# A change to a kernel

A Trainium2 kernel in raw Bass. Each change is traced through the code before it is run; then its result is given, and at the end why.

## The inputs

From the reference program:

~~~python
kernel_name = 'mk_prb_d1_jaxref_r4_306c30'
_drawn_inputs = setup_inputs
def setup_inputs(seed: int=0):
    np.random.seed(seed)
    _w = jnp.asarray
    def _L0_attn_setup():
        import jax, jax.numpy as jnp
        import numpy as np
        import math
        NH, NKV, D = (32, 8, 128)
        def _alibi_slopes(n):
            cp2 = 2 ** math.floor(math.log2(n))
            base = 2.0 ** (-8.0 / cp2)
            slopes = base ** np.arange(1, cp2 + 1, dtype=np.float32)
            if cp2 != n:
                extra_base = 2.0 ** (-4.0 / cp2)
                extra = extra_base ** np.arange(1, 1 + 2 * (n - cp2), 2, dtype=np.float32)
                slopes = np.concatenate([slopes, extra])
            return slopes.astype(np.float32)
        key = jax.random.key(seed)
        k1, k2, k3 = jax.random.split(key, 3)
        B, S, H = (4, 256, 1024)
        qkv_out = NH * D + 2 * NKV * D
        return {'hidden_states': jax.random.normal(k1, (B, S, H), jnp.float32) * 0.02, 'w_qkv': jax.random.normal(k2, (H, qkv_out), jnp.float32) * 0.02, 'w_o': jax.random.normal(k3, (NH * D, H), jnp.float32) * 0.02}
    _L0_attn_in = _L0_attn_setup()
    def _L0_ffn_setup():
        import jax, jax.numpy as jnp
        import numpy as np
        RANKS = (8, 16, 32, 64)
        TOPK = 1
        SCALING = 1.0 / 4
        key = jax.random.key(seed)
        ks = jax.random.split(key, 7)
        D_IN, D_OUT, MAX_R, N_RANKS = (1024, 1024, 64, len(RANKS))
        B_, S_ = (4, 512)
        return {'hidden_states': jax.random.normal(ks[0], (B_, S_, D_IN), jnp.float32), 'W': jax.random.normal(ks[1], (D_OUT, D_IN), jnp.float32) * 0.02, 'b': jax.random.normal(ks[2], (D_OUT,), jnp.float32) * 0.02, 'A': jax.random.normal(ks[3], (MAX_R, D_IN), jnp.float32) * 0.02, 'B': jnp.zeros((D_OUT, MAX_R), jnp.float32) + jax.random.normal(ks[4], (D_OUT, MAX_R), jnp.float32) * 0.02, 'gate_w': jax.random.normal(ks[5], (N_RANKS, D_IN), jnp.float32) * 0.02, 'gate_b': jax.random.normal(ks[6], (N_RANKS,), jnp.float32) * 0.02}
    _L0_ffn_in = _L0_ffn_setup()
    _d = {'L0_attn_hidden_states': _L0_attn_in['hidden_states'], 'L0_attn_w_qkv': _L0_attn_in['w_qkv'], 'L0_attn_w_o': _L0_attn_in['w_o'], 'L0_ffn_W': _L0_ffn_in['W'], 'L0_ffn_b': _L0_ffn_in['b'], 'L0_ffn_A': _L0_ffn_in['A'], 'L0_ffn_B': _L0_ffn_in['B'], 'L0_ffn_gate_w': _L0_ffn_in['gate_w'], 'L0_ffn_gate_b': _L0_ffn_in['gate_b']}
    _x0 = _d['L0_attn_hidden_states']
    _d['L0_attn_hidden_states'] = jax.random.normal(jax.random.fold_in(jax.random.key(seed), 1), (4, 512, 1024), dtype=_x0.dtype)
    del _x0
    return _d
def setup_inputs(seed=0):
    import zlib
    import numpy as np
    out = dict(_drawn_inputs(seed))
    spreads = {}
    factors = {'L0_ffn_b': 3.562, 'L0_ffn_gate_b': 25.518}
    for name, (base, spread) in spreads.items():
        noise = np.random.default_rng([zlib.crc32(name.encode()), seed]).standard_normal(out[name].shape)
        drawn = base * np.exp(spread * noise) if base else spread * noise
        out[name] = jnp.asarray(drawn.astype(out[name].dtype))
    for name, factor in factors.items():
        out[name] = (out[name] * factor).astype(out[name].dtype)
    return out
~~~

## The kernel

This version passes the check below. Parts that the changes do not touch are left out, as marked.

~~~python
from contextlib import ExitStack
import numpy as np
import concourse.bass as bass
from concourse import mybir
ALU = mybir.AluOpType
ACT = mybir.ActivationFunctionType
AX = mybir.AxisListType
F32 = mybir.dt.float32
F32R = mybir.dt.float32r
P = 128
HIDDEN = 1024
HEADS = 32
KV_HEADS = 8
G = HEADS // KV_HEADS
D = 128
BATCH = 4
SEQ = 512
# ... lines 18 to 26 left out
PAIRS = BATCH // 2
TT = 8
KT = 4
QT = SEQ // P
# ... lines 31 to 33 left out
MATRICES = 7
VALUES, KEYS, FFN, Q0, Q1, Q2, Q3 = range(MATRICES)
QUERIES = {Q0: 0, Q1: 1, Q2: 2, Q3: 3}
STEPS = 7
STARTS = (0, 1, 3)
LAST = Q3
TOTAL = PAIRS * MATRICES * STEPS
UNITS = BATCH * HEADS
SETS = UNITS // G
# ... lines 43 to 50 stand in the diff
        def at(name, offset, shape, dt=F32):
            return nc.alloc_sbuf_tensor_at(name, shape, dt, offset=base + offset)
        def sem(name):
            return ctx.enter_context(nc.semaphore(name))
        K = 1024
        x_hi = at("x_hi", 0, [P, STEPS, KT, SEQ], F32R)
        x_lo = at("x_lo", 56 * K, [P, STEPS, KT, SEQ], F32R)
        x_raw = at("x_raw", 56 * K, [P, STEPS, KT, SEQ])
        w_hi = at("w_hi", 112 * K, [P, 3, 1024], F32R)
        w_lo = at("w_lo", 124 * K, [P, 3, 1024], F32R)
        raw = [at(f"raw{i}", (136 + 8 * i) * K, [P, KT * 512]) for i in range(4)]
        res_a = at("res_a", 168 * K, [P, 4, 512])
        res_b = at("res_b", 176 * K, [P, 4, 512])
        res_hi = at("res_hi", 184 * K, [P, 4, 512], F32R)
        lora_hi = at("lora_hi", 184 * K, [P, HIDDEN], F32R)
        lora_lo = at("lora_lo", 188 * K, [P, HIDDEN], F32R)
        lora_raw = at("lora_raw", 176 * K, [P, HIDDEN])
        rows = at("rows", 16 * K, [P, TT, HIDDEN])
        ag_raw = at("ag_raw", 192 * K, [P, 8 * AG])
        ag_hi = at("ag_hi", 192 * K + 2176, [P, 8 * AG], F32R)
        ag_lo = at("ag_lo", 192 * K + 4352, [P, 8 * AG], F32R)
        ag_rows = at("ag_rows", 192 * K + 6528, [P, 1024])
        ag_out = at("ag_out", 192 * K + 10624, [P, TT, AG])
        u_mask = at("u_mask", 192 * K, [P, TT, R])
        u_hi = at("u_hi", 192 * K + 2176, [P, 1024], F32R)
# ... lines 76 to 84 stand in the diff
        moments = at("moments", rest + 640, [P, TT, 2])
        rstd = at("rstd", rest + 704, [P, TT])
# ... lines 87 to 95 left out
        row_inv = at("row_inv", rest + 1632, [P, QT])
        d_mask = at("d_mask", rest + 1664, [P, QT, R])
# ... lines 98 to 104 stand in the diff
        pt_hi = at("pt_hi", 66 * K, [P, NP], F32R)
        pt_lo = at("pt_lo", 71 * K, [P, NP], F32R)
        wo = at("wo", 76 * K, [P, STEPS, 2, 1024], F32R)
# ... lines 108 to 119 stand in the diff
        score_bank = {3: ps_c[:, :], 2: ps_b[:, 0:3 * P], 0: ps_a[:, 0:P], 1: ps_a[:, P:3 * P]}
        t_banks = [(ps_t0, 0, 512), (ps_t1, 512, 512), (ps_o, 1024, 256)]
# ... lines 122 to 144 left out
        s_bank = sem("s_bank")
# ... lines 146 to 171 left out
        s_u_hi = sem("s_u_hi")
        s_u_lo = sem("s_u_lo")
# ... lines 174 to 185 stand in the diff
        s_exp = sem("s_exp")
        s_inv = sem("s_inv")
# ... lines 188 to 192 left out
        s_at_raw = sem("s_at_raw")
# ... lines 194 to 196 left out
        s_fill = sem("s_fill")
# ... lines 198 to 200 left out
        def number(pr, m, st):
            return (pr * MATRICES + m) * STEPS + st
# ... lines 203 to 226 left out
        WEIGHT = (0, 1, 0, 3, 2, 1, 3)
        SUM = {2: 3, 3: 1, 4: 2, 5: 4}
# ... lines 229 to 235 left out
        def unit(n):
            pr, rest_ = n // (2 * HEADS), n % (2 * HEADS)
            g, b, h = rest_ // (2 * G), rest_ // G % 2, rest_ % G
            return pr, g, b, h
        def fills(n):
            s, c = (n - 1) // G - 1, (n - 1) % G
            if s < 0 or s >= SETS:
                return []
            return [(s, part // STEPS, part % STEPS) for part in SHARES[c]]
        def shaped(n):
            s, c = n // G - 1, n % G
            if c == 0:
                return ([], [(s, 0)]) if 0 <= s < SETS else ([], [])
            if not 0 <= s < SETS:
                return [], []
            return {1: ([(s, 1), (s, 2), (s, 3)], [(s, 4), (s, 5), (s, 6)]),
# ... lines 252 to 271 stand in the diff
            sp.dma_start(ident[:, :], consts[:, SEQ:SEQ + P]).then_inc(s_ident, 16)
            def tokens(pr, t):
                if pr:
                    sp.wait_ge(s_bank, 4 * (number(pr - 1, LAST, t + 2) + 1))
                for j in range(2):
                    sp.dma_start(rows[:, 2 * t + j, :],
                                 x[bass.ds((pr * 2 + j) * SEQ + t * P, P), :]).then_inc(s_rows[2 * t + j], 16)
            def weights(pr, m, i, st):
# ... lines 280 to 295 stand in the diff
            tokens(0, 2)
            tokens(0, 3)
            for i in range(1, 4):
                weights(0, 0, i, None)
            for pr in range(PAIRS):
# ... lines 301 to 311 stand in the diff
                        sp.wait_ge(s_w_lo, split(number(pr, m, 2), 1))
# ... lines 313 to 320 stand in the diff
                        sp.wait_ge(s_w_lo, split(number(pr, m, 4), 1))
                        sp.dma_start(raw[2][:, :], w_all[follow, 2]).then_inc(s_raw[2], 16)
                        if m == LAST:
                            tokens(pr + 1, 1)
                        sp.wait_ge(s_w_lo, split(number(pr, m, 5), 1))
                        sp.dma_start(raw[1][:, :], w_all[follow, 1]).then_inc(s_raw[1], 16)
                        if m == LAST:
                            tokens(pr + 1, 2)
                        sp.wait_ge(s_w_lo, split(number(pr, m, 6), 1))
# ... lines 330 to 350 stand in the diff
            def results(n):
                for b in range(2):
                    last = SETS // PAIRS - 2 + b
                    if n == G * (last + 2) + 3:
                        for t in range(QT):
                            sp.wait_ge(s_acc, PARTS * last + (STEPS if t % 2 == 0 else PARTS))
                            store_out(0, b, t)
                    if n == G * (last + 2) + 4:
                        for t in range(QT):
                            tt = b * QT + t
                            sp.wait_ge(s_out[tt], 16)
                            sp.dma_start(acc[:, tt, :], acc_s[bass.ds((TT + tt) * P, P), :]).then_inc(s_acc_in[tt], 16)
            sp.wait_ge(s_bank, 4 * (number(PAIRS - 1, LAST, 2) + 1))
            for n in range(UNITS):
# ... lines 365 to 374 left out
                sp.dma_start(q[:, n % 2].bitcast(F32), qk_s[pr * 2 + b, g * G + h]).then_inc(s_q[n % 2], 16)
                if h == 0:
                    if n >= 2 * G:
                        sp.wait_ge(s_o, n - G)
# ... lines 379 to 382 left out
            for t in range(2 * QT):
                sp.wait_ge(s_acc, PARTS * (SETS - 2 + t // QT) + (STEPS if t % 2 == 0 else PARTS))
                store_out(PAIRS - 1, t // QT, t % QT)
            for tt in range(TT):
                sp.wait_ge(s_out[tt], 16 * PAIRS)
        @block.gpsimd
        def _(pool):
            pool.dma_start(gbias[:, :], gate_b.partition_broadcast(P)).then_inc(s_const, 16)
            pool.dma_start(slopes[:, :], consts[:, SEQ + P:SEQ + P + HEADS]).then_inc(s_const, 16)
            pool.dma_start(lora_raw[0:LK, :], w_lora).then_inc(s_lora_raw, 16)
            def differences(pr, t):
                i, mine = pr * QT + t, slice(t * P, (t + 1) * P)
# ... lines 395 to 398 left out
                nc.gpsimd.tensor_tensor(t3, b22, t3, ALU.subtract).then_inc(s_t, 1)
                nc.gpsimd.tensor_tensor(t2, b22, t1, ALU.subtract).then_inc(s_t, 1)
                if pr and t == 0:
                    pool.wait_ge(s_bank, 4 * number(pr, VALUES, 0))
                pool.wait_ge(s_x_raw, 3 * i + 3)
                pool.wait_ge(s_t, 3 * i + 2)
                nc.gpsimd.tensor_tensor(t4, b21, t2, ALU.subtract).then_inc(s_t, 1)
            differences(0, 0)
            def store(m, pr, i, j, level, source, signal):
# ... lines 408 to 412 left out
                    return
# ... lines 414 to 428 stand in the diff
            for pr in range(PAIRS):
                for m in range(MATRICES):
# ... lines 431 to 439 left out
                    if m == FFN:
# ... lines 441 to 449 left out
                        pool.wait_ge(s_drain_v, drained(number(pr, m, 1), 3)[1])
# ... lines 451 to 453 left out
                        pool.wait_ge(s_drain_v, drained(number(pr, m, 4), 3)[1])
                        pool.dma_start(block_of(acc_s, pr, 1, 1), res_a[:, :, :]).then_inc(s_store_a, 16)
                        pool.wait_ge(s_drain_v, drained(number(pr, m, 5), 3)[1])
# ... lines 457 to 459 left out
                        pool.wait_ge(s_drain_v, drained(number(pr, m, 6), 3)[1])
                        pool.dma_start(block_of(acc_s, pr, 1, 0), res_b[:, :, :]).then_inc(s_store_b, 16)
# ... lines 462 to 468 stand in the diff
                        store(m, pr, i, j, 1, res[:, :, :], signal)
# ... lines 470 to 476 stand in the diff
                    store(m, pr, 1, 0, 1, res_b[:, :, :], s_store_b)
                    if m == LAST and pr + 1 < PAIRS:
                        differences(pr + 1, 0)
            def out_sum(s, tile, k):
                b11, b21, b12, b22 = at_blocks(s, tile)
                to = op_raw[:, tile * STEPS + k]
                first, second = {3: (b12, b11), 2: (b22, op_raw[:, tile * STEPS + 3]), 4: (b22, b12),
                                 6: (b21, op_raw[:, tile * STEPS + 2])}[k]
                if s:
                    pool.wait_ge(s_fill, PARTS * (s - 1) + tile * STEPS + k + 1)
                if k in (2, 6):
                    pool.wait_ge(s_op_sum, len(OUT_SUMS) * s + OUT_SUMS.index((tile, {2: 3, 6: 2}[k])) + 1)
                nc.gpsimd.tensor_tensor(to, first, second, ALU.subtract).then_inc(s_op_sum, 1)
            def out_low(s, part):
                if s:
                    pool.wait_ge(s_fill, PARTS * (s - 1) + part + 1)
# ... lines 493 to 501 stand in the diff
                        out_sum(s, tile, k)
                if at_once:
                    pool.wait_ge(s_at_raw, G * (s + 1))
                    for tile, k in OUT_SUMS[2:4]:
                        out_sum(s, tile, k)
                for part in at_once:
                    out_low(*part)
                if at_once:
                    out_sum(s, *OUT_SUMS[4])
                if c == 2 and later:
                    for tile, k in OUT_SUMS[5:8]:
# ... lines 513 to 518 stand in the diff
                (st_hi, st_lo), (mv_hi, mv_lo) = st, mv
                pe.matmul(to, st_hi, mv_hi, start=start, stop=False, skip_group_check=True)
                pe.matmul(to, st_hi, mv_lo, start=False, stop=False, skip_group_check=True)
                return pe.matmul(to, st_lo, mv_hi, start=False, stop=stop, skip_group_check=True)
            def operand(n, kt, s):
                _, m, st = place(n)
                slot, at_ = (2 * n + kt // 2) % 3, 512 * (kt % 2)
                if m in (VALUES, FFN):
                    mine, whole = slice(s * P, (s + 1) * P), slice(at_, at_ + 512)
                    return ((x_hi[:, st, kt, mine], x_lo[:, st, kt, mine]),
                            (w_hi[:, slot, whole], w_lo[:, slot, whole]))
                mine = slice(at_ + s * P, at_ + (s + 1) * P)
                return ((w_hi[:, slot, mine], w_lo[:, slot, mine]),
# ... lines 532 to 537 left out
            def lora(to, s, half, operands):
                mine, cols = slice(s * P, (s + 1) * P), slice(half * 512, (half + 1) * 512)
# ... lines 540 to 544 left out
            def step(pr, m, st):
# ... lines 546 to 550 left out
                for kt in range(KT):
# ... lines 552 to 557 left out
                    for s in range(4):
# ... lines 559 to 571 left out
                        if kt == KT - 1:
                            last.then_inc(s_bank, 1)
            def turn(pr, t):
                for c, bank in enumerate(turned(pr, t)):
# ... lines 576 to 578 left out
                    if t == 0 and pr:
                        pe.wait_ge(*drained(number(pr, VALUES, 0) - 2, c))
                    if t == 1 and pr:
                        pe.wait_ge(*drained(number(pr, VALUES, 0) - 1, c))
# ... lines 583 to 590 left out
            def first_tile(pr, t):
# ... lines 592 to 602 left out
                last.then_inc(s_bank, 1)
# ... lines 604 to 611 left out
            def between(pr, m, st):
                n = number(pr, m, st)
                one, two, three = (bank_of(n + 1, s) for s in range(3))
# ... lines 615 to 674 left out
            def transposes(n):
                pe.wait_ge(s_probs, n + 1)
                for (to, _, _), blocks in zip(t_banks, (
                        [(0, i) for i in range(4)], [(1, 1), (1, 2), (1, 3), (3, 3)], [(2, 2), (2, 3)])):
                    if to is ps_o and n:
                        pe.wait_ge(s_at_raw, n)
                    for c, (j, i) in enumerate(blocks):
                        last = pe.transpose(to[:, c * P:(c + 1) * P],
                                            probs[:, n % 2, OFF[i] + j * P:OFF[i] + (j + 1) * P], ident[:, :])
                    last.then_inc(s_pt, 1)
            def attend(n):
                s = n // G
                if n % G == 0:
                    pe.wait_ge(s_v[s % 2], 16 * (s // 2 + 1))
                pe.wait_ge(s_pt_lo, 3 * n + 3)
                for j in (0, 1, 3, 2):
                    width, tile = SEQ - j * P, slice(j * P, (j + 1) * P)
                    last = product(ps_o[:, j * P:SEQ], (v[:, s % 2, 0, tile], v[:, s % 2, 1, tile]),
                                   (pt_hi[:, TOFF[j]:TOFF[j] + width], pt_lo[:, TOFF[j]:TOFF[j] + width]),
                                   j == 0, j == 2)
                last.then_inc(s_o, 1)
            def fill_in(s, tile, k):
# ... lines 697 to 703 stand in the diff
                for kt in range(2):
                    cols = slice(kt * 512, (kt + 1) * 512)
                    last = product(fill[f % 2][:, :], (op_hi[:, part, kt, :], op_lo[:, part, kt, :]),
                                   (wo[:, k, 0, cols], wo[:, k, 1, cols]), kt == 0 and k in STARTS, kt == 1)
                last.then_inc(s_fill, 1)
            pe.wait_ge(s_ident, 16)
            turn(0, 0)
            for pr in range(PAIRS):
                first_step(pr)
                for m in range(MATRICES):
                    for st in range(1 if m == VALUES else 0, STEPS):
                        after_between(pr, m, st)
                        step(pr, m, st)
            for n in (TOTAL - 2, TOTAL - 1):
# ... lines 718 to 734 left out
        def _(act):
            def high(to, source, signal):
                nc.scalar.activation(to, source, ACT.Copy).then_inc(signal, 1)
            def weights(n, half):
# ... lines 739 to 742 left out
                if before >= 0:
                    if before % 2:
                        act.wait_ge(s_bank, 4 * (before // 2 + 1))
                    else:
                        act.wait_ge(s_first, before // 2 + 1)
                if half == 0:
                    if st in SUM:
                        act.wait_ge(s_sum, sums(pr, m) + SUM[st])
                    else:
                        act.wait_ge(s_raw[WEIGHT[st]], loaded(pr, m, st))
                high(w_hi[:, (2 * n + half) % 3, :], raw[WEIGHT[st]][:, half * 1024:(half + 1) * 1024], s_w_hi)
            def deviation(pr, t):
                act.wait_ge(s_var, pr * QT + t + 1)
                two = slice(2 * t, 2 * t + 2)
                nc.scalar.activation(root[:, two], root[:, two], ACT.Sqrt).then_inc(s_std, 1)
# ... lines 758 to 763 left out
            def turned_tile(pr, t):
                i, mine = pr * QT + t, slice(t * P, (t + 1) * P)
# ... lines 766 to 771 left out
            def second_tile(pr, t):
                i, mine = pr * QT + t, slice(t * P, (t + 1) * P)
# ... lines 774 to 788 left out
            def leave(n):
# ... lines 790 to 792 left out
                if st in (0, 2, 3):
# ... lines 794 to 798 left out
                    for s in range(4):
                        act.wait_ge(s_bank, 4 * n + s + 1)
                        high(res[:, s, :], bank_of(n, s)[:, :], s_drain_a)
                    return
                i = {1: 0, 4: 1, 5: 2, 6: 3}[st]
                if st == 6:
                    act.wait_ge(s_store_h, stores_h(pr, m, 3))
                    act.wait_ge(s_res_lo, 3 * plain(pr, m) + 3)
                    for s in range(4):
                        act.wait_ge(s_bank, 4 * n + s + 1)
# ... lines 809 to 848 left out
            def transposed(n):
                for i, (ps, to, width) in enumerate(t_banks):
                    act.wait_ge(s_pt, 3 * n + i + 1)
                    high(pt_hi[:, to:to + width], ps[:, 0:width], s_pt_hi)
# ... lines 853 to 858 left out
            def outputs(n):
                s = n // G
# ... lines 861 to 867 stand in the diff
                    tile = probs[:, n % 2, OFF[i]:OFF[i] + (i + 1) * P]
                    last = nc.scalar.activation(tile, tile, ACT.Copy, scale=row_inv[:, i:i + 1])
                last.then_inc(s_probs, 1)
            def out_high(s, part):
                k = part % STEPS
                if s:
                    act.wait_ge(s_fill, PARTS * (s - 1) + part + 1)
                if k in (0, 1, 5):
                    act.wait_ge(s_at_raw, G * s + (2 if k == 0 else G))
# ... lines 877 to 891 stand in the diff
            turned_tile(0, 0)
            normalised(0, 1)
# ... lines 894 to 897 left out
            for pr in range(PAIRS):
                operands(pr)
                for m in range(MATRICES):
                    for st in range(STEPS):
                        n = number(pr, m, st)
                        weights(n + 1, 0)
                        later_operand(pr, m, st, 0)
                        if m or st:
# ... lines 906 to 918 stand in the diff
                if 2 <= n < UNITS + 2:
                    outputs(n - 2)
                for part in at_once:
                    out_high(*part)
# ... lines 923 to 928 left out
                        exponential(n, c)
                for part in later:
# ... lines 931 to 940 stand in the diff
                dve.wait_ge(s_link, links[0])
            def low(to, source, high, signal):
                nc.vector.tensor_tensor(to, source, high.bitcast(F32), ALU.subtract).then_inc(signal, 1)
            def weights(n, half):
                if n >= TOTAL:
                    return
                dve.wait_ge(s_w_hi, split(n, half))
                low(w_lo[:, (2 * n + half) % 3, :], raw[WEIGHT[place(n)[2]]][:, half * 1024:(half + 1) * 1024],
                    w_hi[:, (2 * n + half) % 3, :], s_w_lo)
            def deviation(pr, t):
# ... lines 951 to 959 left out
                two = slice(2 * t, 2 * t + 2)
                nc.vector.tensor_scalar(root[:, two], moments[:, two, 1], EPS, None, ALU.add).then_inc(s_var, 1)
            def reciprocals(pr, t):
                i = pr * QT + t
                two = slice(2 * t, 2 * t + 2)
# ... lines 965 to 972 left out
            def turned_tile(pr, t):
                i, mine = pr * QT + t, slice(t * P, (t + 1) * P)
                b11 = in_tiles(turned(pr, t)[0])
                dve.wait_ge(s_x_raw, 3 * i + 1)
                nc.vector.tensor_tensor(x_raw[:, 3, :, mine], x_raw[:, 4, :, mine], b11, ALU.subtract).then_inc(s_t1, 1)
                dve.wait_ge(s_x0_hi, i + 1)
                low(x_lo[:, 0, :, mine], b11, x_hi[:, 0, :, mine], s_x0_lo)
            def second_tile(pr, t):
                i, mine = pr * QT + t, slice(t * P, (t + 1) * P)
# ... lines 982 to 992 left out
            def later_operand(pr, m, st, half):
# ... lines 994 to 996 left out
                part = slice(2 * half, 2 * half + 2)
                low(x_lo[:, st + 1, part, :], x_raw[:, st + 1, part, :], x_hi[:, st + 1, part, :], s_x_lo)
            def weight_sums(pr, m, st):
                a11, a12, a21, a22 = (r[:, :] for r in raw)
                g = pr * MATRICES + m
                if st == 0:
                    dve.wait_ge(s_raw[2], 16 * (g + 1))
                    dve.wait_ge(s_raw[3], 16 * (2 * g + 1))
                    nc.vector.tensor_tensor(a22, a21, a22, ALU.add).then_inc(s_sum, 1)
                    dve.wait_ge(s_sum, sums(pr, m) + 1)
                    nc.vector.tensor_tensor(a21, a11, a21, ALU.subtract).then_inc(s_sum, 1)
                    dve.wait_ge(s_w_lo, split(number(pr, m, 0), 1))
                    dve.wait_ge(s_sum, sums(pr, m) + 2)
                    nc.vector.tensor_tensor(a11, a22, a11, ALU.subtract).then_inc(s_sum, 1)
                if st == 1:
                    dve.wait_ge(s_w_lo, split(number(pr, m, 1), 1))
                    dve.wait_ge(s_sum, sums(pr, m) + 3)
                    nc.vector.tensor_tensor(a12, a12, a11, ALU.subtract).then_inc(s_sum, 1)
            def add(res, n, s):
                dve.wait_ge(s_bank, 4 * n + s + 1)
                nc.vector.tensor_tensor(res[:, s, :], bank_of(n, s)[:, :], res[:, s, :], ALU.add).then_inc(s_drain_v, 1)
            def leave(n):
# ... lines 1019 to 1035 left out
                if st == 6:
                    dve.wait_ge(s_store_b, stores_r(pr, m, 1))
                    for s in range(4):
                        dve.wait_ge(s_last_hi, 4 * plain(pr, m) + s + 1)
                        low(res_b[:, s, :], bank_of(n, s)[:, :], res_hi[:, s, :], s_drain_v)
# ... lines 1041 to 1103 left out
            def gate_scores():
# ... lines 1105 to 1108 left out
                nc.vector.tensor_tensor(d, z, gate_col[:, 0].unsqueeze(2).to_broadcast([P, TT, E]),
                                        ALU.subtract).then_inc(s_gate, 1)
# ... lines 1111 to 1121 left out
            def gate_masks():
# ... lines 1123 to 1136 left out
                nc.vector.tensor_tensor(d_mask[:, :, :], u_mask[:, 0:QT, :], u_mask[:, QT:TT, :],
                                        ALU.subtract).then_inc(s_u, 1)
# ... lines 1139 to 1141 left out
            def maxima(n):
                pr, g, b, h = unit(n)
                dve.wait_ge(s_bias, (pr * KV_HEADS + g) * G + h + 1)
                if n >= 2:
                    dve.wait_ge(s_pt, 3 * (n - 1))
                for c, i in enumerate((3, 2, 0, 1)):
                    if i != 1:
                        dve.wait_ge(s_scores, 3 * n + c + 1)
                    nc.vector.tensor_tensor_reduce(
                        out=probs[:, n % 2, OFF[i]:OFF[i] + (i + 1) * P], in0=score_bank[i],
                        in1=bias[:, h, SEQ - (i + 1) * P:SEQ], scale=-SCALE, scalar=3e38,
                        op0=ALU.add, op1=ALU.min, accum_out=neg_max[:, i:i + 1]).then_inc(s_neg_max, 1)
# ... lines 1154 to 1161 left out
            def transposed(n):
                for i, (ps, to, width) in enumerate(t_banks):
                    dve.wait_ge(s_pt_hi, 3 * n + i + 1)
                    low(pt_lo[:, to:to + width], ps[:, 0:width], pt_hi[:, to:to + width], s_pt_lo)
            def add_fill(s, tile, k):
                pr, _, b, _ = unit(s * G)
                f = PARTS * s + tile * STEPS + k
                half, second = {0: (0, 0), 1: (0, 0), 2: (0, 1), 3: (1, 1), 4: (1, 1), 5: (0, 1), 6: (1, 0)}[k]
                tt = b * QT + 2 * second + tile
                dve.wait_ge(s_acc_in[tt], 16 * (pr + 1))
                dve.wait_ge(s_fill, f + 1)
                before = f - {1: 1, 4: 1, 5: 3}.get(k, 7)
                if before >= 0:
# ... lines 1175 to 1195 stand in the diff
            reciprocals(0, 1)
            turned_tile(0, 0)
# ... lines 1198 to 1201 left out
            for pr in range(PAIRS):
                operands(pr)
                for m in range(MATRICES):
                    for st in range(STEPS):
                        n = number(pr, m, st)
# ... lines 1207 to 1212 left out
                        if m or st:
# ... lines 1214 to 1228 stand in the diff
                if 1 <= n < UNITS:
                    maxima(n)
# ... lines 1231 to 1233 left out
                    transposed(n - 1)
                if n < UNITS:
# ... lines 1236 to 1241 stand in the diff
    dist = np.where(rel >= 0, np.sqrt(np.maximum(rel, 0).astype(np.float32)), np.float32(MASKED))
    slopes = np.float32(2.0 ** (-8.0 / HEADS)) ** np.arange(1, HEADS + 1, dtype=np.float32)
# ... lines 1244 to 1247 left out
def kernel(L0_attn_hidden_states, L0_attn_w_qkv, L0_attn_w_o, L0_ffn_W, L0_ffn_b, L0_ffn_A, L0_ffn_B,
# ... lines 1249 to 1254 left out
    matrices = {VALUES: w_qkv[:, 5], KEYS: w_qkv[:, 4], FFN: np.asarray(L0_ffn_W).T,
# ... lines 1256 to 1272 left out
~~~

## The check

Each version is built for the chip and then run in the instruction-level simulator with its race detector on. The run must end, and the outputs must be finite and agree with the reference within bounds. A version can fail by a data race, a semaphore race, a deadlock, NaN or inf, wrong values, a read of memory that it has not written, or a refusal by the build. The simulator fills memory that was never written with NaN and refuses most reads of bytes that still belong to an earlier tile.

## Change 1, to the kernel above

~~~diff
--- before.py
+++ after.py
@@ -43,8 +43,8 @@
 PARTS = 2 * STEPS
 SHARES = (range(0, 4), range(4, 7), range(7, 11), range(11, 14))
 OUT_SUMS = ((0, 3), (1, 3), (0, 2), (0, 6), (0, 4), (1, 2), (1, 6), (1, 4))
-OUT_SPLITS = (0, 1, 6, 3, 4, 2, 5)
-CHUNKS = KV_HEADS * 2
+OUT_SPLITS = {3: (0, 1), 4: (2, 3), 5: (4, 5), 6: (6,)}
+GROUPS = SETS // 2
 def block_program(nc, x, w_all, w_o, w_ag, w_lora, gate_b, consts, out):
     with ExitStack() as ctx:
         base = 16512
@@ -76,9 +76,6 @@
         u_lo = at("u_lo", 192 * K + 6528, [P, 1024], F32R)
         d_hi = at("d_hi", 192 * K, [P, 512], F32R)
         d_lo = at("d_lo", 192 * K + 10624, [P, 512], F32R)
-        wp_raw = at("wp_raw", 192 * K, [P, 4, 512])
-        wp_hi = at("wp_hi", 200 * K, [P, 512], F32R)
-        wp_lo = at("wp_lo", 202 * K, [P, 512], F32R)
         rest = 192 * K + 12800
         ident = at("ident", rest, [P, P])
         stats = at("stats", rest + 512, [P, 2, 2, 6])
@@ -98,7 +95,8 @@
         q = at("q", 0, [P, 2, 2, SEQ], F32R)
         k = at("k", 8 * K, [P, 2, 2, SEQ], F32R)
         v = at("v", 16 * K, [P, 2, 2, SEQ], F32R)
-        at_raw = [at(f"at_raw{i}", (24, 42)[i] * K, [P, G, SEQ]) for i in range(2)]
+        wo_raw = [at(f"wo_raw{i}", (24, 28, 42, 46)[i] * K, [P, 1024]) for i in range(4)]
+        at_raw = [[at(f"at_raw{i}{j}", ((160, 164), (168, 50))[i][j] * K, [P, 2, SEQ]) for j in range(2)] for i in range(2)]
         dist = at("dist", 32 * K, [P, SEQ])
         bias = at("bias", 34 * K, [P, G, SEQ])
         probs = at("probs", 56 * K, [P, 2, NP])
@@ -108,12 +106,12 @@
         op_hi = at("op_hi", 132 * K, [P, PARTS, 2, P], F32R)
         op_lo = at("op_lo", 146 * K, [P, PARTS, 2, P], F32R)
         op_raw = at("op_raw", 146 * K, [P, PARTS, 2, P])
+        wo_sum = at("wo_sum", 76 * K, [P, STEPS, 2, 1024])
         acc = at("acc", 172 * K, [P, TT, HIDDEN])
         qk_s = nc.dram_tensor("qk_s", (BATCH, HEADS + KV_HEADS, P, 2, SEQ), F32).ap()
         v_s = nc.dram_tensor("v_s", (BATCH, KV_HEADS, P, 2, QT, D), F32).ap()
         acc_s = nc.dram_tensor("acc_s", (TOKENS, HIDDEN), F32).ap()
         lora_s = nc.dram_tensor("lora_s", (2, LK, HIDDEN), F32).ap()
-        wo_s = nc.dram_tensor("wo_s", (KV_HEADS, STEPS, P, 2, 1024), F32).ap()
         banks = [ctx.enter_context(nc.psum_tensor(f"ps{i}", [P, 512], F32)) for i in range(8)]
         ps_c, ps_b, ps_a, ps_t0, ps_t1, ps_o = banks[0:6]
         fill = banks[6:8]
@@ -174,12 +172,10 @@
         s_q = [sem(f"s_q{i}") for i in range(2)]
         s_k = [sem(f"s_k{i}") for i in range(2)]
         s_v = [sem(f"s_v{i}") for i in range(2)]
-        s_wp_raw = sem("s_wp_raw")
-        s_wp_hi = sem("s_wp_hi")
-        s_wp_lo = sem("s_wp_lo")
-        s_wp_sum = sem("s_wp_sum")
-        s_wp_store = sem("s_wp_store")
-        s_wo = [sem(f"s_wo{i}") for i in range(STEPS)]
+        s_wo_raw = [sem(f"s_wo_raw{i}") for i in range(4)]
+        s_wo_sum = sem("s_wo_sum")
+        s_wo_hi = sem("s_wo_hi")
+        s_wo_lo = sem("s_wo_lo")
         s_bias = sem("s_bias")
         s_scores = sem("s_scores")
         s_neg_max = sem("s_neg_max")
@@ -252,20 +248,31 @@
                     2: ([], [(s, i) for i in range(7, 11)]),
                     3: ([], [(s, i) for i in range(11, 14)])}[c]
         def at_blocks(s, tile):
-            raw_ = at_raw[s % 2]
+            one, two = at_raw[s % 2]
             first, second = slice(tile * P, (tile + 1) * P), slice((tile + 2) * P, (tile + 3) * P)
-            return raw_[:, 0:2, first], raw_[:, 2:4, first], raw_[:, 0:2, second], raw_[:, 2:4, second]
+            return one[:, :, first], two[:, :, first], one[:, :, second], two[:, :, second]
         def op_source(s, part):
             tile, k = part // STEPS, part % STEPS
             b11, b21, _, b22 = at_blocks(s, tile)
             return {0: b11, 1: b21, 5: b22}.get(k, op_raw[:, part])
-        def splits(pr, m, st):
-            if m not in QUERIES:
+        def out_splits(n):
+            if n < G:
+                return [(0, i) for i in OUT_SPLITS[3 + n]]
+            group = (n - 2 * G) // (2 * G) + 1
+            since = n - (2 * group - 1) * G
+            if not 0 < group < GROUPS:
                 return []
-            first = 2 * ((pr * G + QUERIES[m]) * STEPS + st)
-            return [(i // STEPS, i % STEPS) for i in (first, first + 1)]
-        def landed(s, k):
-            return s_wo[k], 16 * (s // 2 + 1)
+            return [(group, i) for i in OUT_SPLITS.get(since, ())]
+        def out_sums_in(n):
+            return [(group, step) for group, i in out_splits(n) for step in {0: (4,), 2: (2, 5), 3: (3,)}.get(i, ())]
+        WO_SUMS = (4, 2, 5, 3)
+        def summed(group, step):
+            return len(WO_SUMS) * group + WO_SUMS.index(step) + 1
+        def used(group, step):
+            return PARTS * (2 * group - 1) + STEPS + step + 1
+        def wo_source(step):
+            return {0: wo_raw[0][:, :], 1: wo_raw[1][:, :], 6: wo_raw[3][:, :], 4: wo_raw[2][:, :],
+                    5: wo_raw[1][:, :]}.get(step, wo_sum[:, step, 1])
         block = ctx.enter_context(nc.Block())
         @block.sync
         def _(sp):
@@ -280,16 +287,6 @@
                 if st is not None:
                     sp.wait_ge(s_w_lo, split(number(pr, m, 0) + st, 1))
                 sp.dma_start(raw[i][:, :], w_all[m, i]).then_inc(s_raw[i], 16)
-            def chunk(pr, m, i):
-                c = 2 * (pr * G + QUERIES[m]) + i
-                if m == Q0 and i == 0:
-                    sp.wait_ge(s_bank, 4 * number(pr, FFN, 6) + 4)
-                if c:
-                    sp.wait_ge(s_wp_lo, STEPS * c)
-                for half in range(2):
-                    head = c // 2 * G + 2 * half + c % 2
-                    sp.dma_start(wp_raw[:, half::2, :],
-                                 w_o[bass.ds(head * P, P), :].rearrange("p (j c) -> p j c", j=2)).then_inc(s_wp_raw, 16)
             tokens(0, 0)
             tokens(0, 1)
             weights(0, 0, 0, None)
@@ -301,11 +298,7 @@
                 for m in range(MATRICES):
                     if m == VALUES:
                         sp.wait_ge(s_xt, 2 * TT * (pr + 1))
-                        if pr:
-                            sp.wait_ge(s_wp_store, 32 * CHUNKS // 2 * STEPS)
                         sp.dma_start(ag_raw[:, :], w_ag).then_inc(s_ag_raw, 16)
-                    if m in QUERIES:
-                        chunk(pr, m, 0)
                     follow = None if pr == PAIRS - 1 and m == MATRICES - 1 else (m + 1) % MATRICES
                     if follow is not None:
                         sp.wait_ge(s_sum, sums(pr, m) + 4)
@@ -313,8 +306,6 @@
                         sp.dma_start(raw[0][:, :], w_all[follow, 0]).then_inc(s_raw[0], 16)
                     sp.wait_ge(s_w_lo, split(number(pr, m, 3), 1))
                     sp.dma_start(raw[3][:, :], w_all[m, 3]).then_inc(s_raw[3], 16)
-                    if m in QUERIES:
-                        chunk(pr, m, 1)
                     if m == LAST and follow is not None:
                         tokens(pr + 1, 0)
                     if follow is not None:
@@ -330,21 +321,31 @@
                         sp.dma_start(raw[3][:, :], w_all[follow, 3]).then_inc(s_raw[3], 16)
                         if m == LAST:
                             tokens(pr + 1, 3)
+            def out_block(group, i):
+                half, pair = i // 2, i % 2
+                head = group % KV_HEADS * G + 2 * pair
+                sp.dma_start(wo_raw[i][:, :].rearrange("p (h c) -> p h c", h=2),
+                             w_o[bass.ds(head * P, 2 * P), half * 512:(half + 1) * 512].rearrange("(h p) c -> p h c", p=P)
+                             ).then_inc(s_wo_raw[i], 16)
             def out_weights(n):
-                if n == 2:
+                if n == 0:
+                    sp.wait_ge(s_bank, 4 * (number(PAIRS - 1, LAST, 5) + 1))
+                    for i in range(3):
+                        out_block(0, i)
+                if n == 1:
                     sp.wait_ge(s_bank, 4 * TOTAL)
-                    sp.wait_ge(s_wp_store, 32 * CHUNKS * STEPS)
-                    for i in range(STEPS):
-                        sp.dma_start(wo[:, i].bitcast(F32), wo_s[0, i]).then_inc(s_wo[i], 16)
+                    out_block(0, 3)
                     sp.wait_ge(s_store_h, stores_h(2, VALUES, 0))
                     sp.wait_ge(s_store_a, stores_r(2, VALUES, 0))
                     sp.wait_ge(s_store_b, stores_r(2, VALUES, 0))
                     for tt in range(TT):
                         sp.dma_start(acc[:, tt, :], acc_s[bass.ds(tt * P, P), :]).then_inc(s_acc_in[tt], 16)
-                for s, tile, i in fills(n - 2):
-                    if s % 2 and tile and s + 1 < SETS:
-                        sp.wait_ge(s_fill, PARTS * s + STEPS + i + 1)
-                        sp.dma_start(wo[:, i].bitcast(F32), wo_s[(s + 1) // 2 % KV_HEADS, i]).then_inc(s_wo[i], 16)
+                group = n // (2 * G)
+                if n % (2 * G) == G + 1 and group + 1 < GROUPS:
+                    sp.wait_ge(s_wo_lo, STEPS * (group + 1))
+                    sp.wait_ge(s_wo_sum, len(WO_SUMS) * (group + 1))
+                    for i in range(4):
+                        out_block(group + 1, i)
             def store_out(pr, b, t):
                 tt = b * QT + t
                 sp.dma_start(out[bass.ds((pr * TT + tt) * P, P), :], acc[:, tt, :]).then_inc(s_out[tt], 16)
@@ -414,15 +415,6 @@
                 first = (HEADS if m == KEYS else 8 * QUERIES[m]) + 4 * i
                 pool.dma_start(qk_s[b, first:first + 4, :, level, :].rearrange("h p c -> p h c"),
                                source).then_inc(signal, 16)
-            def store_splits(pr, m, first, end):
-                for st in range(first, end):
-                    for c, i in splits(pr, m, st):
-                        k, count = OUT_SPLITS[i], STEPS * c + i + 1
-                        mine = slice(c % 2 * 512, c % 2 * 512 + 512)
-                        pool.wait_ge(s_wp_hi, count)
-                        pool.dma_start(wo_s[c // 2, k, :, 0, mine], wp_hi[:, :].bitcast(F32)).then_inc(s_wp_store, 16)
-                        pool.wait_ge(s_wp_lo, count)
-                        pool.dma_start(wo_s[c // 2, k, :, 1, mine], wp_lo[:, :].bitcast(F32)).then_inc(s_wp_store, 16)
             def block_of(dram, pr, i, j):
                 b = pr * 2 + j
                 return dram[bass.ds(b * SEQ, SEQ), i * 512:(i + 1) * 512].rearrange("(t p) c -> p t c", p=P)
@@ -462,7 +454,6 @@
                         continue
                     for c, (i, j, res, signal) in enumerate(((0, 0, res_a, s_store_a), (1, 1, res_a, s_store_a),
                                                              (0, 1, res_b, s_store_b))):
-                        store_splits(pr, m, (0, 2, 5)[c], (2, 5, 6)[c])
                         pool.wait_ge(s_res_hi, lo + c + 1)
                         store(m, pr, i, j, 0, res_hi[:, :, :].bitcast(F32), s_store_h)
                         pool.wait_ge(s_res_lo, lo + c + 1)
@@ -470,7 +461,6 @@
                     if m == LAST and pr == PAIRS - 1:
                         pool.wait_ge(s_bank, 4 * (number(pr, m, 4) + 1))
                         pool.dma_start(dist[:, :], consts[:, 0:SEQ]).then_inc(s_const, 16)
-                    store_splits(pr, m, 6, 7)
                     pool.wait_ge(s_last_hi, 4 * (plain(pr, m) + 1))
                     store(m, pr, 1, 0, 0, res_hi[:, :, :].bitcast(F32), s_store_h)
                     pool.wait_ge(s_drain_v, drained(number(pr, m, 6), 3)[1])
@@ -493,9 +483,30 @@
                 pool.wait_ge(s_op_hi, PARTS * s + part + 1)
                 nc.gpsimd.tensor_tensor(op_lo[:, part], op_source(s, part), op_hi[:, part].bitcast(F32),
                                         ALU.subtract).then_inc(s_op_lo, 1)
+            def wo_sums(group, step):
+                a11, a12, a21, a22 = (r[:, :] for r in wo_raw)
+                to, first, second, op = {4: (a21, a11, a21, ALU.subtract), 2: (wo_sum[:, 2, 1], a22, a21, ALU.subtract),
+                                         5: (a12, a12, wo_sum[:, 2, 1], ALU.subtract),
+                                         3: (wo_sum[:, 3, 1], wo_sum[:, 2, 1], a11, ALU.add)}[step]
+                if step == 4:
+                    pool.wait_ge(s_wo_raw[0], 16 * (group + 1))
+                    pool.wait_ge(s_wo_raw[2], 16 * (group + 1))
+                if step == 2:
+                    pool.wait_ge(s_wo_raw[3], 16 * (group + 1))
+                if step in (2, 3) and group:
+                    pool.wait_ge(s_fill, used(group, step))
+                elif step in (2, 3):
+                    pool.wait_ge(s_bank, 4 * TOTAL)
+                if step != 4:
+                    pool.wait_ge(s_wo_sum, summed(group, 4 if step == 2 else 2))
+                if step == 5:
+                    pool.wait_ge(s_wo_lo, STEPS * group + 2)
+                nc.gpsimd.tensor_tensor(to, first, second, op).then_inc(s_wo_sum, 1)
             for n in range(UNITS + G + 1):
                 at_once, later = shaped(n)
                 s, c = n // G - 1, n % G
+                for group, step in out_sums_in(n) if c == 3 or n < G else ():
+                    wo_sums(group, step)
                 if c == 0 and at_once + later:
                     pool.wait_ge(s_at_raw, G * s + 2)
                     for tile, k in OUT_SUMS[0:2]:
@@ -513,6 +524,8 @@
                         out_sum(s, tile, k)
                 for part in later:
                     out_low(*part)
+                for group, step in out_sums_in(n) if c != 3 and n >= G else ():
+                    wo_sums(group, step)
         @block.tensor
         def _(pe):
             def product(to, st, mv, start, stop):
@@ -697,7 +710,7 @@
                 part = tile * STEPS + k
                 f = PARTS * s + part
                 if s % 2 == 0 and tile == 0:
-                    pe.wait_ge(*landed(s, k))
+                    pe.wait_ge(s_wo_lo, STEPS * (s // 2) + k + 1)
                 pe.wait_ge(s_op_lo, f + 1)
                 if f >= 2:
                     pe.wait_ge(s_acc, f - 1)
@@ -861,7 +874,7 @@
                 act.wait_ge(s_o, n + 1)
                 if s >= 2:
                     act.wait_ge(s_op_lo, PARTS * (s - 1))
-                high(at_raw[s % 2][:, n % G, :], ps_o[:, :], s_at_raw)
+                high(at_raw[s % 2][n % G // 2][:, n % 2, :], ps_o[:, :], s_at_raw)
             def normalise(n):
                 act.wait_ge(s_inv, n + 1)
                 for i in range(QT):
@@ -877,15 +890,17 @@
                 else:
                     act.wait_ge(s_op_sum, len(OUT_SUMS) * s + OUT_SUMS.index((part // STEPS, k)) + 1)
                 high(op_hi[:, part], op_source(s, part), s_op_hi)
-            def out_split(c, i):
-                k = OUT_SPLITS[i]
-                if c or i:
-                    act.wait_ge(s_wp_store, 32 * (STEPS * c + i))
-                if k in SUM:
-                    act.wait_ge(s_wp_sum, 4 * (c + 1))
+            def out_split(group, step):
+                if group:
+                    act.wait_ge(s_fill, used(group, step))
                 else:
-                    act.wait_ge(s_wp_raw, 32 * (c + 1))
-                high(wp_hi[:, :], wp_raw[:, WEIGHT[k], :], s_wp_hi)
+                    act.wait_ge(s_bank, 4 * TOTAL)
+                if step in WO_SUMS:
+                    act.wait_ge(s_wo_sum, summed(group, step))
+                else:
+                    i = {0: 0, 1: 1, 6: 3}[step]
+                    act.wait_ge(s_wo_raw[i], 16 * (group + 1))
+                high(wo[:, step, 0], wo_source(step), s_wo_hi)
             deviation(0, 0)
             normalised(0, 0)
             deviation(0, 1)
@@ -906,13 +921,9 @@
                             leave(n - 1)
                         gate_ends(pr, m, st)
                         later_operand(pr, m, st, 1)
-                        for part in splits(pr, m, st)[:1]:
-                            out_split(*part)
                         weights(n + 1, 1)
                         gate_parts(pr, m, st)
                         ahead(pr, m, st)
-                        for part in splits(pr, m, st)[1:]:
-                            out_split(*part)
                 leave(number(pr, MATRICES - 1, STEPS - 1))
             for n in range(UNITS + G + 1):
                 at_once, later = shaped(n)
@@ -931,10 +942,11 @@
                     out_high(*part)
                 if n < UNITS:
                     normalise(n)
+                for part in out_splits(n):
+                    out_split(*part)
         @block.vector
         def _(dve):
             links = [0]
-            sums_done = [0]
             def link(ins):
                 links[0] += 1
                 ins.then_inc(s_link, 1)
@@ -1175,21 +1187,11 @@
                     dve.wait_ge(s_acc, before + 1)
                 to = acc[:, tt, half * 512:(half + 1) * 512]
                 nc.vector.tensor_tensor(to, fill[f % 2][:, :], to, ALU.add).then_inc(s_acc, 1)
-            def out_sums():
-                a11, a12, a21, a22 = (wp_raw[:, i, :] for i in range(4))
-                for to, first, second, op in ((a22, a21, a22, ALU.add), (a21, a11, a21, ALU.subtract),
-                                              (a11, a22, a11, ALU.subtract), (a12, a12, a11, ALU.subtract)):
-                    nc.vector.tensor_tensor(to, first, second, op).then_inc(s_wp_sum, 1)
-                    sums_done[0] += 1
-                    dve.wait_ge(s_wp_sum, sums_done[0])
-            def out_split(c, i):
-                dve.wait_ge(s_wp_hi, STEPS * c + i + 1)
-                if c or i:
-                    dve.wait_ge(s_wp_store, 32 * (STEPS * c + i))
-                low(wp_lo[:, :], wp_raw[:, WEIGHT[OUT_SPLITS[i]], :], wp_hi[:, :], s_wp_lo)
-                if i == 2:
-                    dve.wait_ge(s_wp_lo, STEPS * c + i + 1)
-                    out_sums()
+            def out_split(group, step):
+                dve.wait_ge(s_wo_hi, STEPS * group + step + 1)
+                if step == 2:
+                    dve.wait_ge(s_wo_sum, len(WO_SUMS) * (group + 1))
+                low(wo[:, step, 1], wo_source(step), wo[:, step, 0], s_wo_lo)
             deviation(0, 0)
             reciprocals(0, 0)
             deviation(0, 1)
@@ -1214,15 +1216,11 @@
                             results(n - 1)
                         gate_ends(pr, m, st)
                         later_operand(pr, m, st, 1)
-                        for part in splits(pr, m, st)[:1]:
-                            out_split(*part)
                         weights(n + 1, 1)
                         if st == 0:
                             weight_sums(pr, m, st)
                         gate_parts(pr, m, st)
                         ahead(pr, m, st)
-                        for part in splits(pr, m, st)[1:]:
-                            out_split(*part)
                 leave(number(pr, MATRICES - 1, STEPS - 1))
             for n in range(UNITS + G + 1):
                 todo = fills(n)
@@ -1236,6 +1234,8 @@
                     inverses(n)
                 for f in todo[1:]:
                     add_fill(*f)
+                for part in out_splits(n):
+                    out_split(*part)
 def constants():
     row = np.arange(P)[:, None]
     rel = row - (np.arange(SEQ)[None, :] - (SEQ - P))
~~~

### Trace

1. The hunks in order.
   - Constants: `OUT_SPLITS` becomes a dict with keys 3 to 6, and `GROUPS = SETS // 2` replaces `CHUNKS`.
   - SBUF: `wp_raw`, `wp_hi` and `wp_lo` go. `wo_raw` arrives at 24, 28, 42 and 46 K. `at_raw` becomes four 4 KiB pieces at 160, 164, 168 and 50 K. `wo_sum` aliases `wo` at 76 K, and DRAM `wo_s` goes.
   - Semaphores: the `s_wp_*` family and `s_wo[k]` go. `s_wo_raw[4]`, `s_wo_sum`, `s_wo_hi` and `s_wo_lo` arrive.
   - Helpers: `at_blocks` is re-indexed. `out_splits`, `out_sums_in`, `summed`, `used` and `wo_source` are new.
   - sync: `chunk` goes, `out_block` arrives, and `out_weights` is rewritten.
   - gpsimd: `store_splits` goes, `wo_sums` arrives.
   - tensor: `fill_in` waits on `s_wo_lo`.
   - scalar and vector: `out_split` moves from the projection loops to the unit loop.

2. Do the new addresses collide? `wo` is 7*2*1024*4 = 56 KiB, 76 to 132 K. `op_hi` is 132 to 146 K, `op_lo` 146 to 160 K, `acc` 172 to 204 K. `at_raw` at 160 to 172 K fits the gap between `op_lo` and `acc`. `bias` is 34 to 42 K, `wo_raw[2]` and `wo_raw[3]` take 42 to 50 K, the last `at_raw` piece 50 to 54 K, and `probs` starts at 56 K. No live attention buffers overlap.

3. Do the first loads run over projection data? `x_hi` has 8 KiB per step, so `wo_raw[0]` and `[1]` lie in step 3 and `wo_raw[2]` in step 5. They load after `number(PAIRS - 1, LAST, 5) + 1`, when step 5 is done. `wo_raw[3]` (46 to 50 K) reaches into step 6 and waits for `4 * TOTAL`. `at_raw[0]` covers old `raw[3]`, whose readers precede the score chain behind `s_o`. `at_raw[1][0]` covers `res_a`, and sync waits for `s_store_a` at `n == 1`, ahead of the query load for unit 4 that leads to the first write there. These close.

4. Are the weights the same combinations? `out_block` gives column half `i // 2` and head pair `i % 2`, as the old `wp_raw` index did. The old sums give step 4 = a11 - a21, step 2 = a21 + a22 - a11, step 3 = a21 + a22, step 5 = a12 minus step 2. The new ones give a11 - a21, then a22 minus that, then a12 minus step 2, then step 2 plus a11. The values agree up to rounding.

5. Group 0 by hand. `n < G` uses `OUT_SPLITS[3 + n]`: n=0 does steps 0 and 1, n=1 does 2 and 3, n=2 does 4 and 5, n=3 does 6.
   - `out_sums_in` gives sum 4 at n=0, then 2, 5, 3 at n=1, and `s_wo_sum` reaches 4.
   - Sum 5 overwrites `wo_raw[1]` after `s_wo_lo` >= 2, so step 1 has been read by then.
   - The step 2 low part overwrites `wo_sum[:, 2, 1]` in place. Is it still wanted by sums 5 and 3? The vector side waits for `len(WO_SUMS) * (group + 1)` = 4 first, so no.
   - `s_wo_lo` ends at 7. The waits at `fill_in`, `STEPS * (s // 2) + k + 1`, are 1 to 7 for set 0. Group 0 completes.

6. Is the reload for group 1 reached? At n=5, `n % 8 == G + 1` and group = 0. The waits are `s_wo_lo` 7 and `s_wo_sum` 4, both met. Four blocks load, and each `s_wo_raw` goes to 32.

7. Does `out_splits` produce all seven steps for group 1? The lines are `group = (n - 2 * G) // (2 * G) + 1` and `since = n - (2 * group - 1) * G`, with G = 4.
   - n=4..7: (-4..-1)//8 + 1 = 0, so the result is the empty list.
   - n=8: group 1, since 8 - 4 = 4, steps 2 and 3.
   - n=9: since 5, steps 4 and 5. n=10: since 6, step 6.
   - n=11..15: since 7 to 11, nothing.
   - n=16: group 2, since 16 - 12 = 4.
   
   In general n = 8g..8g+7 gives since 4..11. The value 3 never occurs, so steps 0 and 1 are never listed for any group from 1 to 15.

8. What hangs on the missing entries? `out_sums_in` maps `0: (4,)`, so `wo_sums(group, 4)` is never issued for group 1. Pool at n=8 has c = 0 after `n // G - 1, n % G`, so it goes to the late call `if c != 3 and n >= G`. That issues `wo_sums(1, 2)`, which waits `s_fill` >= `used(1, 2)` = 14 + 7 + 3 = 24 and `s_wo_sum` >= `summed(1, 4)` = 4 + 0 + 1 = 5. Only `wo_sums` increments `s_wo_sum`, it stands at 4, and the instruction waiting is the next to raise it. The wait for 5 can never be met.

9. Could the fill wait alone be met? Set 1 fills are spread by `fills(n)`: n=9 has parts 0 to 3, n=10 parts 4 to 6, n=11 parts 7 to 10. A count of 24 means set 1, part 9, at n=11. Before stalling at n=8, Pool has issued for set 1 only `out_low(1, 0)`, because `shaped(8)` gives `([], [(1, 0)])`. `fill_in` waits `s_op_lo` >= f + 1, so part 1 of set 1 never starts and `s_fill` cannot pass 15. ACT, too, reaches `out_split(1, 2)` at the end of n=8 and waits for the same 24, so it issues no work for n=9. Both engines are held.

10. Can anything release them? No other engine increments `s_wo_sum`, and `s_fill` comes only from `fill_in`, which needs Pool's `s_op_lo`. Vector at n=8 waits for `s_wo_hi` >= 7 + 2 + 1 = 10, while ACT has raised it to 7. The tensor engine runs out of operands from the stalled engines.

11. Remaining places. `fill_in` for set 2 would wait for `s_wo_lo` >= 8, so no half-written weight is consumed before the stall. The sums are SBUF to SBUF on GpSimd, so the Trainium skill's SBUF page, under which GpSimd reads and writes SBUF, allows them. `acc` loads now sit at n=1 behind `s_bank` 4*TOTAL and the three store waits, so losing `s_wp_store` uncovers nothing there: the buffers it guarded are gone.

12. Weighing. No earlier race or illegal operand was found among the printed lines. The certain fault is the schedule arithmetic: for groups past 0, `since` starts at 4 and is 4 units early against the fills it waits for. The forecast is a run that goes through units 0 to 7 and then stops around unit 8, with Pool waiting for a sum that is never issued and ACT for fills that depend on Pool.

Verdict before the run: it deadlocks (chance of passing: 2 in 100).

### Result

The version deadlocked.

~~~text
DeadlockException: Deadlock detected!
simulate(): machine quiescent with 9 timeline(s) still parked — deadlock:
  Core 0: PE waits for ACT, ACT waits for PE.
  Core 0: PE is stuck at I-9656 (Matmult, kernel.py:695): s_at_raw (Sem185) is 7 and must be >= 8. ACT I-19644 (Activation, kernel.py:750) would add 1, but comes 4 instructions after I-19638, where ACT is stuck; 120 more instructions would add to it.
  Core 0: ACT is stuck at I-19638 (EventSemaphore, just before kernel.py:750): s_fill (Sem189) is 15 and must be >= 24. PE I-9665 (Matmult, kernel.py:535) would add 1, but comes 8 instructions after I-9656, where PE is stuck; 432 more instructions would add to it.
  Core 0: SP is stuck at I-346 (DMACopy, kernel.py:375): s_scores (Sem176) is 30 and must be >= 33. PE I-9700 (Matmult, kernel.py:535) would add 1, but comes 39 instructions after I-9656, where PE is stuck; 353 more instructions would add to it.
  Core 0: PL is stuck at I-1216 (EventSemaphore, just before kernel.py:504): s_fill (Sem189) is 15 and must be >= 24. PE I-9665 (Matmult, kernel.py:535) would add 1, but comes 8 instructions after I-9656, where PE is stuck; 432 more instructions would add to it.
  Core 0: DVE is stuck at I-25688 (EventSemaphore, just before kernel.py:955): s_wo_hi (Sem173) is 7 and must be >= 10. ACT I-19639 (Activation, kernel.py:750) would add 1, but comes 1 instruction after I-19638, where ACT is stuck; 74 more instructions would add to it.
~~~

## Trying a fix

Step 7 found it: `since` runs a set early. The message shows Pool and ACT needing `s_fill` 24 at 15, before unit 11's fill. A repair supplies origin `2 * group * G`, step 6 before unit 14's fills, and a reload after the splits; of the two latter, step 6's place is a second slip.

~~~diff
--- before.py
+++ after.py
@@ -44,5 +44,5 @@
 SHARES = (range(0, 4), range(4, 7), range(7, 11), range(11, 14))
 OUT_SUMS = ((0, 3), (1, 3), (0, 2), (0, 6), (0, 4), (1, 2), (1, 6), (1, 4))
-OUT_SPLITS = {3: (0, 1), 4: (2, 3), 5: (4, 5), 6: (6,)}
+OUT_SPLITS = {3: (0, 1), 4: (2, 3), 5: (4, 5, 6), 6: ()}
 GROUPS = SETS // 2
 def block_program(nc, x, w_all, w_o, w_ag, w_lora, gate_b, consts, out):
@@ -260,5 +260,5 @@
                 return [(0, i) for i in OUT_SPLITS[3 + n]]
             group = (n - 2 * G) // (2 * G) + 1
-            since = n - (2 * group - 1) * G
+            since = n - 2 * group * G
             if not 0 < group < GROUPS:
                 return []
@@ -342,5 +342,5 @@
                         sp.dma_start(acc[:, tt, :], acc_s[bass.ds(tt * P, P), :]).then_inc(s_acc_in[tt], 16)
                 group = n // (2 * G)
-                if n % (2 * G) == G + 1 and group + 1 < GROUPS:
+                if n % (2 * G) == G + 3 and group + 1 < GROUPS:
                     sp.wait_ge(s_wo_lo, STEPS * (group + 1))
                     sp.wait_ge(s_wo_sum, len(WO_SUMS) * (group + 1))
~~~

Group 1 now splits at units 11 to 13, each after the fills it waits for. Step 6 must precede unit 14, whose `add_fill` for part 6 would otherwise stand ahead of the low part it needs. The reload at unit 15 finds `s_wo_lo` at 14 and comes before unit 19. The left-out query and tensor loops could still hold a circular wait, and races past unit 8 were never exercised. Chance of passing: 82 in 100.

The patched version passed the check.

The run confirms the three edits together; the patched version was not run on a chip. The patch cures the fault and gives up no part of the change, only the reload's two-unit lead. Step 6 had to move by the printed order at unit 14. Whether the reload had to leave unit 13 is open, since the place of `out_weights` in sync's loop is left out; no run tested one hunk alone.

## Why change 1 failed

The rule comes from code and message: an in-order engine must not wait for work that depends on its own later instructions. ACT's later `outputs(7)` fed the tensor engine's `transposes(8)`. Before the change only sync waited for fills to reload `wo`, so no compute engine was held by that wait. These waits are in the program, so a chip would hang too (not run).

The trace in hindsight. Steps 7 to 9 decided it: the early `since`, the wait for 24 and the fills at n=11.

Step 9 is false in "only `out_low(1, 0)`": at n=8 Pool also issues the two `OUT_SUMS[0:2]` sums of set 1, since `s_at_raw` >= 6 is met.

Step 10 is false in "runs out of operands": the tensor engine stops at `s_at_raw` 7 of 8.

Step 12 is false in "4 units early against the fills it waits for": steps 2 to 5 are 3 early, step 6 is 2 early.

The missing sum of step 8 is real by the code, but Pool stood at the `s_fill` wait before it, so step 12 is also false in "Pool waiting for a sum that is never issued". In the patched version `since` takes the value 3 at n=11, so steps 0 and 1 and sum 4 are issued. The address and weight checks of steps 2 to 4 raised no fault.

To carry over. When a change moves per-group work into a software-pipelined loop, evaluate its index formula for the first group after the prologue: check that every table key is reached, and that each wait's count is produced without needing later work of the waiting engine.
